# A change to a kernel

A Trainium2 kernel in Tile for eight cores. Each change is traced through the code before it is run; then its result is given, and at the end why.

## The inputs

From the reference program:

~~~python
kernel_name = 'mk_macaron_d1_jaxref_r4_7f045b'
~~~

The reference program's inputs, by name, type and shape, before any split over the cores:

~~~text
L0_attn_hidden: bfloat16 [8, 1024, 256]
L0_attn_Wk: bfloat16 [64, 256]
L0_attn_Wv: bfloat16 [64, 256]
L0_attn_Wq: bfloat16 [64, 256]
L0_attn_Wo: bfloat16 [256, 64]
L0_attn_ckw: bfloat16 [64, 4]
L0_attn_ckb: bfloat16 [64]
L0_attn_cvw: bfloat16 [64, 4]
L0_attn_cvb: bfloat16 [64]
L0_attn_cqw: bfloat16 [64, 4]
L0_attn_cqb: bfloat16 [64]
L0_attn_mW1: bfloat16 [64, 64]
L0_attn_mW2: bfloat16 [64, 64]
L0_attn_aW: bfloat16 [64, 256]
L0_attn_ab: bfloat16 [64]
L0_attn_eW: bfloat16 [64, 256]
L0_attn_eb: bfloat16 [64]
L0_attn_tW: bfloat16 [64, 256]
L0_attn_tb: bfloat16 [64]
L0_attn_norm_g: bfloat16 [256]
L0_attn_gW: bfloat16 [256, 256]
L0_attn_gb: bfloat16 [256]
L0_ffn_gate_w: bfloat16 [256, 8]
L0_ffn_w1: bfloat16 [8, 256, 1024]
L0_ffn_w2: bfloat16 [8, 1024, 256]
~~~

## The kernel

This version passes the check below. Parts that the changes do not touch are left out, as marked.

~~~python
import numpy as np
import ml_dtypes
from concourse import mybir
import concourse.bass as bass
G = [list(range(8))]
bf = mybir.dt.bfloat16
f32 = mybir.dt.float32
hf = mybir.dt.float16
i32 = mybir.dt.int32
ALU = mybir.AluOpType
ACT = mybir.ActivationFunctionType
AX = mybir.AxisListType
CAP = 320
SLOTS = 384
def input_shard_spec():
    return {
        "L0_ffn_w1": (("core_a", "core_b", "hbm"), None, None),
        "L0_ffn_w2": (("core_a", "core_b", "hbm"), None, None),
    }
def _consts():
    p = np.arange(128)[:, None]
    m = np.arange(128)[None, :]
    parts_b, parts_f, parts_h, parts_w = {}, {}, {}, {}
# ... lines 24 to 27 left out
    parts_w["itT"] = np.repeat(np.tile(np.arange(64), 16)[None, :], 128, 0)
    parts_w["rst"] = np.repeat(np.tile(np.arange(64) > 0, 8)[None, :], 128, 0)
# ... lines 30 to 44 left out
    parts_f["it8"] = np.repeat(8 - np.arange(8)[None, :], 128, 0)
    parts_f["lom"] = np.repeat(((m[:, :16]) == (p + 1) % 16)[:, None, :], 6, 1).reshape(128, 96)
    parts_f["eps"] = np.full((128, 1), 1e-5)
    parts_f["top1"] = (p < 64)
    parts_f["one64"] = np.ones((128, 64))
    def pack(parts):
        off, cols, o = {}, [], 0
        for k, v in parts.items():
            v = np.asarray(v, dtype=np.float32)
            off[k] = (o, v.shape[1])
            o += v.shape[1]
            cols.append(v)
        return np.concatenate(cols, 1), off
# ... lines 58 to 66 left out
def kernel(tc, ins, outs):
    nc = tc.nc
    V, S, P, T = nc.vector, nc.scalar, nc.gpsimd, nc.tensor
    cbn, bo, cfn, fo, coren, chn, ho, cwn, wo = _consts()
    I = {k[3:]: v for k, v in ins.items()}
# ... lines 72 to 74 left out
    with tc.sbuf_pool(name="cst", bufs=1) as cp, tc.sbuf_pool(name="wrk", bufs=2) as wp, \
            tc.sbuf_pool(name="sm", bufs=2) as sp, \
            tc.tile_pool(name="dr", bufs=1, space=bass.MemoryType.DRAM) as dp, \
            tc.psum_pool(name="ps", bufs=2) as pp:
        def ps(shape, tag, dt=f32):
            return pp.tile(shape, dt, name=tag, tag=tag, bufs={"pc": 4, "pu": 2, "po": 2}[tag])
        cbt = cp.tile([128, cbn.shape[1]], bf, name="cbt")
        cht = cp.tile([128, chn.shape[1]], hf, name="cht")
        cft = cp.tile([128, cfn.shape[1]], f32, name="cft")
        crt = cp.tile([128, 65], f32, name="crt")
        cwt = cp.tile([128, cwn.shape[1]], bf, name="cwt")
        xb = cp.tile([128, 8, 256], bf, name="xb")
        nc.sync.dma_start(out=xb[:], in_=hid[bass.ds(pid, 1)].rearrange("o (j p) d -> p (o j) d", p=128))
        nc.scalar.dma_start(out=cbt[:], in_=nc.inline_tensor(cbn, name="cb")[:, :])
        nc.scalar.dma_start(out=cht[:], in_=nc.inline_tensor(chn, name="ch")[:, :])
        nc.sync.dma_start(out=cft[:], in_=nc.inline_tensor(cfn, name="cf")[:, :])
        nc.sync.dma_start(out=crt[:], in_=nc.inline_tensor(coren, name="cr")[bass.ds(pid, 1)].rearrange("o p f -> p (o f)"))
        nc.gpsimd.dma_start(out=cwt[:], in_=nc.inline_tensor(cwn, name="cw_")[:, :])
        def cw_(k):
            o, n = wo[k]
            return cwt[:, o:o + n]
        def cb(k):
            o, n = bo[k]
            return cbt[:, o:o + n]
        def cf(k):
            o, n = fo[k]
            return cft[:, o:o + n]
        def ch(k):
            o, n = ho[k]
            return cht[:, o:o + n]
        ident = cb("ident")
        idh = ch("ident")
        gw = cp.tile([128, 2, 8], bf, name="gw")
        nc.scalar.dma_start(out=gw[:], in_=I["ffn_gate_w"].rearrange("(k p) e -> p k e", p=128))
        w1t = cp.tile([128, 2, 1024], bf, name="w1t")
        w2t = cp.tile([128, 8, 256], bf, name="w2t")
        nc.scalar.dma_start(out=w1t[:], in_=I["ffn_w1"].rearrange("o (k p) f -> p (o k) f", p=128))
        nc.scalar.dma_start(out=w2t[:], in_=I["ffn_w2"].rearrange("o (k p) d -> p (o k) d", p=128))
        wraw = cp.tile([128, 4, 256], bf, name="wraw")
# ... lines 114 to 117 left out
        cw = cp.tile([128, 2, 4], bf, name="cw")
# ... lines 119 to 121 left out
        bb = cp.tile([128, 4], bf, name="bb")
# ... lines 123 to 127 left out
        gWr = cp.tile([128, 2, 256], bf, name="gWr")
        nc.scalar.dma_start(out=gWr[:], in_=I["attn_gW"].rearrange("(k p) d -> p k d", p=128))
        Wor = cp.tile([128, 2, 64], bf, name="Wor")
        nc.scalar.dma_start(out=Wor[:], in_=I["attn_Wo"].rearrange("(k p) d -> p k d", p=128))
        ngc = cp.tile([128, 2], bf, name="ngc")
        nc.scalar.dma_start(out=ngc[:], in_=I["attn_norm_g"].rearrange("(k p) -> p k", p=128), )
        gbr = cp.tile([1, 2, 256], bf, name="gbr")
        nc.scalar.dma_start(out=gbr[:, 0, :], in_=I["attn_gb"][:].unsqueeze(0))
        nc.scalar.dma_start(out=gbr[:, 1, :], in_=I["attn_norm_g"][:].unsqueeze(0))
        mw = cp.tile([64, 2, 64], bf, name="mw")
        nc.scalar.dma_start(out=mw[:, 0, :], in_=I["attn_mW1"][:, :])
        nc.scalar.dma_start(out=mw[:, 1, :], in_=I["attn_mW2"][:, :])
        gw9 = cp.tile([128, 2, 9], bf, name="gw9")
        V.memset(gw9[:], -1.0 / 256)
        V.tensor_copy(gw9[:, :, 0:8], gw[:])
        csum = cp.tile([128, 8], f32, name="csum")
        pg = ps([128, 8], "po")
# ... lines 145 to 147 left out
        bbf = cp.tile([128, 4], f32, name="bbf")
        V.tensor_copy(bbf[:], bb[:])
        V.tensor_scalar(bbf[:, 2:3], bb[:, 2:3], 0.5, None, op0=ALU.mult)
        cwf = cp.tile([128, 2, 4], f32, name="cwf")
        V.tensor_copy(cwf[:], cw[:])
        wrh = cp.tile([128, 2, 256], hf, name="wrh")
        P.tensor_copy(wrh[:, 0, :], wraw[:, 2, :])
        P.tensor_copy(wrh[0:64, 1, :], wraw[0:64, 3, :])
        gWh = cp.tile([128, 2, 256], hf, name="gWh")
        wsc = cp.tile([128, 2, 4, 256], hf, name="wsc")
# ... lines 158 to 160 left out
        WT = cp.tile([128, 2, 10, 128], hf, name="WT")
        for k in range(2):
            for h in range(2):
                pt = ps([128, 5, 128], "po", hf)
# ... lines 165 to 178 left out
        ngf = cp.tile([128, 2], f32, name="ngf")
# ... lines 180 to 182 left out
        gWT = cp.tile([128, 2, 256], hf, name="gWT")
        pt = ps([128, 2, 2, 128], "po", hf)
# ... lines 185 to 188 left out
        gbn = cp.tile([1, 256], hf, name="gbn")
        V.tensor_tensor(gbn[:], gbr[:, 0, :], gbr[:, 1, :], op=ALU.mult)
        WoT = cp.tile([64, 256], hf, name="WoT")
        pt = ps([64, 2, 128], "po", bf)
# ... lines 193 to 195 left out
        st = cp.tile([128, 192], f32, name="st0")
        V.memset(st[:], 0.0)
        pt = ps([64, 2, 64], "po", bf)
# ... lines 199 to 203 left out
        stb = cp.tile([128, 128], hf, name="stb0")
        V.tensor_copy(stb[:], st[:, 64:192])
        stD = cp.tile([128, 2, 64], hf, name="stD0")
        V.tensor_copy(stD[:], st[:, 0:64].unsqueeze(1).to_broadcast([128, 2, 64]))
        base = cp.tile([64, 64], hf, name="base0")
        V.tensor_copy(base[:], st[0:64, 0:64])
        w2i = [cp.tile([128, 64], hf, name=f"w2i{i}") for i in range(2)]
# ... lines 211 to 213 left out
        nhalf = cp.tile([128, 8], f32, name="nhalf")
        V.memset(nhalf[:], -0.5)
        def route(xtile, n, evl, tag):
            xT = cp.tile([128, n, 2, 128], bf, name="rxT" + tag)
            pl = ps([128, n, 9], "pc")
            for h in range(0, n, 4):
                w = min(4, n - h)
                pt = ps([128, 4, 2, 128], "po", bf)
                for j in range(w):
                    for k in range(2):
                        T.transpose(pt[:, j, k, :], xtile[:, h + j, k * 128:(k + 1) * 128], ident)
                if n > 1:
                    V.tensor_copy(xT[:, h:h + w], pt[:, 0:w])
                else:
                    S.copy(xT[:, h:h + w], pt[:, 0:w])
                for j in range(w):
                    for k in range(2):
                        T.matmul(pl[:, h + j, :], xT[:, h + j, k, :], gw9[:, k, :], start=(k == 0), stop=(k == 1))
            v = sp.tile([128, n, 8], f32, name="rv" + tag)
            mx = sp.tile([128, n], f32, name="rmx" + tag)
            nmn = sp.tile([128, n], f32, name="rmn" + tag)
            V.tensor_copy(nmn[:], pl[:, :, 8])
            V.tensor_tensor(v[:], csum[:].unsqueeze(1).to_broadcast([128, n, 8]), nmn[:].unsqueeze(2).to_broadcast([128, n, 8]), op=ALU.mult)
            V.tensor_tensor(v[:], v[:], pl[:, :, 0:8], op=ALU.add)
            V.tensor_reduce(mx[:], v[:], axis=AX.X, op=ALU.max)
            V.tensor_tensor(v[:], v[:], mx[:].unsqueeze(2).to_broadcast([128, n, 8]), op=ALU.is_equal)
            V.tensor_tensor(v[:], v[:], cf("it8").unsqueeze(1).to_broadcast([128, n, 8]), op=ALU.mult)
            V.tensor_reduce(evl, v[:], axis=AX.X, op=ALU.max)
        def moe(evl, rows, tag, strided):
            eva = cp.tile([128, 64], f32, name="eva" + tag)
            with tc.collective(replica_groups=G, shared_outs=[eva[:]], sems=1) as cc:
                inc = cc.remote_dma_broadcast_einops(eva[:].rearrange("p (r f) -> p r f", r=8), evl[:], remote_sem=cc.sems[0], repeat="R p f -> S p R f")
                cc.wait_inc(cc.sems[0], inc, acquire=[eva[:]])
            mk = cp.tile([128, 64], bf, name="mk" + tag)
            V.tensor_scalar(mk[:], eva[:], crt[:, 0:1], None, op0=ALU.is_equal)
            ptot = ps([128, 64], "pc")
            T.matmul(ptot[:], cb("ones"), mk[:], start=True, stop=True)
            ppos = ps([128, 64], "pc")
            T.matmul(ppos[:], cb("tri"), mk[:], start=True, stop=True)
            incl = cp.tile([128, 65], f32, name="incl" + tag)
            V.memset(incl[:, 0:1], 0.0)
            V.tensor_tensor_scan(out=incl[:, 1:65], data0=cf("one64"), data1=ptot[:], initial=0.0, op0=ALU.mult, op1=ALU.add)
            u = cp.tile([128, 64], f32, name="u" + tag)
            V.tensor_tensor(u[:], incl[:, 0:64], ppos[:], op=ALU.add)
            posi = cp.tile([128, 64], i32, name="posi" + tag)
            V.tensor_tensor(posi[:], u[:], mk[:], op=ALU.mult)
            lo = cp.tile([128, 64], i32, name="lo" + tag)
            hi = cp.tile([128, 64], i32, name="hi" + tag)
            lob = cp.tile([128, 64], bf, name="lob" + tag)
            hib = cp.tile([128, 64], bf, name="hib" + tag)
            V.tensor_scalar(lo[:], posi[:], 15, None, op0=ALU.bitwise_and)
            V.tensor_copy(lob[:], lo[:])
            V.tensor_tensor(hib[:], posi[:], lo[:], op=ALU.subtract)
            ohh = cp.tile([128, 21, 64], bf, name="ohh" + tag)
            ohl = cp.tile([128, 2, 16, 64], bf, name="ohl" + tag)
            olo = cp.tile([128, 16, 64], bf, name="olo" + tag)
# ... lines 270 to 272 left out
            plist = ps([21, 32], "pc")
# ... lines 274 to 280 left out
            for t in range(64):
                T.matmul(plist[:], ohh[:, :, t], oll[:, :, t], start=(t == 0), stop=(t == 63))
            lst = cp.tile([21, 32], bf, name="lst" + tag)
            V.tensor_copy(lst[:], plist[:])
            pidx = ps([128, 3, 2, 16], "pc")
            sel = cb("selc").rearrange("p (c q) -> p c q", c=3)
            for c in range(3):
                T.matmul(pidx[:, c].rearrange("p a b -> p (a b)"), sel[0:21, c, :], lst[:], start=True, stop=True)
            im = cp.tile([128, 6, 16], f32, name="im" + tag)
            V.tensor_tensor(im[:], pidx[:].rearrange("p c a b -> p (c a) b"), cf("lom").rearrange("p (c b) -> p c b", b=16), op=ALU.mult)
            ir = cp.tile([128, 3, 2], f32, name="ir" + tag)
            V.tensor_reduce(ir[:].rearrange("p c a -> p (c a)"), im[:], axis=AX.X, op=ALU.add)
            gi = cp.tile([128, 3], i32, name="gi" + tag)
            if strided:
                gj = cp.tile([128, 3], i32, name="gj" + tag)
                gt = cp.tile([128, 3], i32, name="gt" + tag)
# ... lines 297 to 303 left out
            xg = cp.tile([128, 3, 256], bf, name="xg" + tag)
# ... lines 305 to 307 left out
            oh8 = cp.tile([128, 8, 64], bf, name="oh8" + tag)
            V.tensor_tensor(oh8[:], eva[:].unsqueeze(1).to_broadcast([128, 8, 64]), cf("it8").unsqueeze(2).to_broadcast([128, 8, 64]), op=ALU.is_equal)
            pt8 = ps([128, 8, 64], "pu")
            T.matmul(pt8[:].rearrange("p e t -> p (e t)"), cb("ones"), oh8[:].rearrange("p e t -> p (e t)"), start=True, stop=True)
            in8 = cp.tile([128, 8, 64], f32, name="in8" + tag)
            V.tensor_tensor_scan(out=in8[:].rearrange("p e t -> p (e t)"), data0=cw_("rst"), data1=pt8[:].rearrange("p e t -> p (e t)"), initial=0.0, op0=ALU.mult, op1=ALU.add)
            V.tensor_tensor(in8[:], in8[:], pt8[:], op=ALU.subtract)
            ohs = cp.tile([128, 8, 8], bf, name="ohs" + tag)
            exs = cp.tile([128, 8, 8], f32, name="exs" + tag)
            evs = cp.tile([128, 8], f32, name="evs" + tag)
# ... lines 318 to 325 left out
            pp8 = ps([128, 8, 8], "pu")
# ... lines 327 to 329 left out
            pos = cp.tile([128, 8], f32, name="pos" + tag)
            V.tensor_reduce(pos[:], exs[:].rearrange("p e t -> p t e"), axis=AX.X, op=ALU.add)
            ta = cp.tile([128, 8], f32, name="ta" + tag)
            tb = cp.tile([128, 8], f32, name="tb" + tag)
# ... lines 334 to 339 left out
            ri = cp.tile([128, 8], i32, name="ri" + tag)
            V.scalar_tensor_tensor(out=ri[:], in0=ta[:], scalar=1023.0, in1=pos[:], op0=ALU.add, op1=ALU.add)
            ya = dp.tile([3, 8, 128, 256], hf, name="ya" + tag)
            with tc.collective(replica_groups=G, shared_outs=[ya[:]], sems=3) as cc:
                incs = []
                for c in range(3):
                    n = 128 if c < 2 else 64
                    s6 = sp.tile([128, 6], f32, name="fs6", bufs=3)
                    mv = sp.tile([128, 2], f32, name="fmv", bufs=3)
                    rs = sp.tile([128, 1], f32, name="frs", bufs=3)
                    xn = wp.tile([128, 256], hf, name="fxn", bufs=3)
# ... lines 351 to 355 left out
                    pt = ps([128, 2, 128], "po", hf)
                    for k in range(2):
                        T.transpose(pt[:, k, 0:n], xn[0:n, k * 128:(k + 1) * 128], idh[0:n, 0:n])
                    xnT = wp.tile([128, 2, 128], hf, name="fxnT", bufs=3)
                    S.copy(xnT[:, :, 0:n], pt[:, :, 0:n])
                    pl = ps([128, 8], "pc")
                    for k in range(2):
                        T.matmul(pl[0:n], xnT[:, k, 0:n], gw[:, k, :], start=(k == 0), stop=(k == 1))
                    hT = wp.tile([128, 8, 128], hf, name="fhT", bufs=3)
                    for f4 in range(2):
                        ph = ps([128, 4, 128], "pu")
# ... lines 367 to 373 left out
                    nm = sp.tile([128, 1], f32, name="fnm", bufs=3)
                    ex = sp.tile([128, 8], f32, name="fex", bufs=3)
                    sm = sp.tile([128, 1], f32, name="fsm", bufs=3)
                    gp = sp.tile([128, 1], f32, name="fgp", bufs=3)
# ... lines 378 to 381 left out
                    py = ps([128, 256], "pc")
                    for f in range(8):
                        T.matmul(py[0:n], hT[:, f, 0:n], w2t[:, f, :], start=(f == 0), stop=(f == 7))
                    y = wp.tile([128, 256], hf, name="fy", bufs=3)
                    V.tensor_scalar(y[0:n], py[0:n], gp[0:n], None, op0=ALU.mult)
                    incs.append(cc.remote_dma_broadcast_einops(ya[c, :, 0:n, :], y[0:n], remote_sem=cc.sems[c], repeat="R p f -> S R p f"))
                for c in range(3):
                    cc.wait_inc(cc.sems[c], incs[c], acquire=[ya[:]])
            return ya[:].rearrange("c r p d -> (c r p) d"), ri
        ygz = [cp.tile([128, 256], hf, name=f"yg{i}") for i in range(16)]
        for t in ygz:
            P.memset(t[:], 0.0)
        def fetch(yrows, ri, j, k):
            P.indirect_dma_start(out=ygz[k][:], out_offset=None, in_=yrows, in_offset=bass.IndirectOffsetOnAxis(ap=ri[:, j:j + 1], axis=0), oob_is_err=False)
            return ygz[k]
        S.preload_act_table_set("natural_log_exp_and_others")
        ev1 = cp.tile([128, 8], f32, name="ev1")
        route(xb, 8, ev1[:], "a")
        yr1, ri1 = moe(ev1, hid.rearrange("b s d -> (b s) d"), "f1", False)
        x1 = cp.tile([128, 8, 256], f32, name="x1")
        hT_ = cp.tile([128, 2, 1024 + 4], hf, name="hdT")
        V.memset(hT_[:, :, 0:4], 0.0)
        spT = cp.tile([64, 1024], hf, name="spT")
        kT = cp.tile([64, 8, 128], hf, name="kT")
        av = cp.tile([128, 8, 128], hf, name="av")
        qT = cp.tile([64, 8, 128], hf, name="qT")
        qq = cp.tile([128, 8, 128], f32, name="qq")
        qAB = cp.tile([128, 8, 128], hf, name="qAB")
        kCD = cp.tile([128, 8, 2, 64], hf, name="kCD")
        kt = cp.tile([128, 8, 64], hf, name="kt")
        k2 = cp.tile([128, 8], f32, name="k2")
        Gs = cp.tile([128, 8, 128], hf, name="Gs")
        M1 = cp.tile([128, 8, 128], hf, name="M1")
        gate = cp.tile([128, 8, 256], hf, name="gate")
        Abc = cp.tile([128, 8, 128], f32, name="Abc")
        Ebc = cp.tile([128, 8, 128], f32, name="Ebc")
        D1 = cp.tile([128, 8, 128], f32, name="D1")
        AB = cp.tile([128, 8, 128], f32, name="AB")
        CD = cp.tile([128, 8, 2, 128], f32, name="CD")
        V.memset(D1[0:64], 0.0)
        zer = cp.tile([128, 128], f32, name="zer")
        V.memset(zer[:], 0.0)
        nth = cp.tile([128, 8], f32, name="nth")
        thp = cp.tile([128, 8, 128], hf, name="thp")
        for j in range(8):
            yg = fetch(yr1, ri1, j, j)
            V.tensor_tensor(x1[:, j, :], xb[:, j, :], yg[:], op=ALU.add)
            s6 = sp.tile([128, 6], f32, name="hs6")
            mv = sp.tile([128, 2], f32, name="hmv")
            rs = sp.tile([128, 1], f32, name="hrs")
            hn = wp.tile([128, 256], hf, name="hn")
# ... lines 433 to 437 left out
            pt = ps([128, 2, 128], "po", hf)
# ... lines 439 to 441 left out
        tz = cp.tile([64, 1024], f32, name="tz")
        tn = cp.tile([64, 1024], f32, name="tn")
        pth = ps([128, 8], "pc")
        for h in range(2):
            hs = slice(h * 512, (h + 1) * 512)
            pj = ps([64, 512], "pc")
# ... lines 448 to 457 left out
        def project_a(j):
            c0 = 1 + j * 128
            pk = ps([128, 128], "po")
            n = 0
            for k in range(2):
                for i in range(4):
                    T.matmul(pk[:], WT[:, k, i, :], hT_[:, k, c0 + i:c0 + i + 128], start=(n == 0), stop=(n == 7))
                    n += 1
            S.activation(kT[:, j, :], pk[0:64], ACT.Identity, bias=bbf[0:64, 0:1])
            V.tensor_scalar(av[64:128, j, :], pk[64:128], bbf[64:128, 0:1], None, op0=ALU.add)
            pq = ps([128, 128], "po")
            n = 0
            for k in range(2):
                for i in range(4):
                    T.matmul(pq[:], WT[:, k, 4 + i, :], hT_[:, k, c0 + i:c0 + i + 128], start=(n == 0), stop=(n == 7))
                    n += 1
            S.activation(qq[:, j, :], pq[:], ACT.Identity, bias=bbf[:, 1:2])
            P.tensor_copy(qT[:, j, :], qq[0:64, j, :])
            pt = ps([128, 64], "po", hf)
            T.transpose(pt[:], kT[:, j, :], idh[0:64, 0:64])
            V.tensor_copy(kt[:, j, :], pt[:])
            dm = wp.tile([128, 64], f32, name="dm")
            V.scalar_tensor_tensor(out=dm[:], in0=kt[:, j, :], scalar=1.0, in1=kt[:, j, :], op0=ALU.mult, op1=ALU.mult, accum_out=k2[:, j:j + 1])
            pg = ps([128, 256], "po")
            for k in range(2):
                T.matmul(pg[:], hT_[:, k, c0 + 3:c0 + 131], gWT[:, k, :], start=(k == 0), stop=False)
            T.matmul(pg[:], ch("ones")[0:1, :], gbn[:], start=False, stop=True)
            S.copy(gate[:, j, :], pg[:])
        def project_b(j):
            c0 = 1 + j * 128
            pae = ps([128, 128], "po")
            for k in range(2):
                T.matmul(pae[:], WT[:, k, 8, :], hT_[:, k, c0 + 3:c0 + 131], start=(k == 0), stop=(k == 1))
            S.activation(thp[:, j, :], pae[:], ACT.Tanh, bias=bbf[:, 2:3], scale=0.5)
            pA = ps([128, 2, 128], "po")
            T.matmul(pA[:, 0, :], ch("la"), thp[:, j, :], start=True, stop=True)
            T.matmul(pA[:, 1, :], ch("le"), thp[:, j, :], start=True, stop=True)
            V.tensor_scalar(Ebc[:, j, :], pA[:, 1, :], 0.45, 0.5, op0=ALU.mult, op1=ALU.add)
            V.tensor_scalar(Abc[:, j, :], pA[:, 0, :], -0.05, 0.95, op0=ALU.mult, op1=ALU.add)
            Ith = wp.tile([128, 128], f32, name="Ith")
            P.tensor_scalar(Ith[:], idh, nth[:, j:j + 1], 1.0, op0=ALU.mult, op1=ALU.mult)
            V.tensor_tensor_scan(out=CD[:, j, 1, :], data0=Ebc[:, j, :], data1=Ith[:], initial=0.0, op0=ALU.mult, op1=ALU.add)
            V.tensor_tensor_scan(out=CD[:, j, 0, :], data0=Abc[:, j, :], data1=CD[:, j, 1, :], initial=0.0, op0=ALU.mult, op1=ALU.add)
            V.tensor_tensor_scan(out=D1[64:128, j, :], data0=Ebc[64:128, j, :], data1=zer[64:128, :], initial=1.0, op0=ALU.mult, op1=ALU.add)
            V.tensor_tensor_scan(out=AB[:, j, :], data0=Abc[:, j, :], data1=D1[:, j, :], initial=cf("top1"), op0=ALU.mult, op1=ALU.add)
            V.tensor_tensor(kCD[:, j], kt[:, j, :].unsqueeze(1).to_broadcast([128, 2, 64]), CD[:, j, :, 127:128].to_broadcast([128, 2, 64]), op=ALU.mult)
            P.tensor_tensor(qAB[:, j, :], qq[:, j, :], AB[:, j, :], op=ALU.mult)
            pgm = ps([128, 128], "po")
            T.matmul(pgm[:], kT[:, j, :], qT[:, j, :], start=True, stop=True)
            V.tensor_tensor(M1[:, j, :], pgm[:], CD[:, j, 0, :], op=ALU.mult)
        def project_c(j):
            pG = ps([128, 128], "po")
            T.matmul(pG[:], kT[:, j, :], kT[:, j + 1, :], start=True, stop=True)
            S.activation(Gs[:, j, :], pG[:], ACT.Copy, scale=CD[:, j, 0, 127:128])
        x2a = dp.tile([8, 8, 128, 256], bf, name="x2a")
        x2b = cp.tile([128, 8, 256], bf, name="x2b")
        ev2 = cp.tile([128, 8], f32, name="ev2")
        project_a(0)
        project_a(1)
        S.preload_act_table_set("silu_and_others")
        project_b(0)
        project_c(0)
        dhr_p = None
        with tc.collective(replica_groups=G, shared_outs=[x2a[:]], sems=8, stream="x2") as c2:
            x2inc = []
            for j in range(8):
                kj = kT[:, j, :]
                w2 = w2i[j % 2]
                ph = ps([64, 128], "pc")
# ... lines 527 to 530 left out
                pht = ps([128, 64], "pc")
# ... lines 532 to 534 left out
                dea = wp.tile([128, 4, 64], hf, name="dea")
                S.activation(dea[:, 3, :], pht[:], ACT.Silu)
                th = wp.tile([128, 64], f32, name="th")
                S.activation(th[:], pht[:], ACT.Tanh, scale=0.5)
                wv = wp.tile([128, 64], f32, name="wv")
                V.tensor_scalar(wv[:], th[:], -0.5, 0.5, op0=ALU.mult, op1=ALU.add)
                m_ = wp.tile([128, 64], f32, name="m_")
                V.scalar_tensor_tensor(out=m_[:], in0=dea[:, 3, :], scalar=1.0, in1=wv[:], op0=ALU.subtract, op1=ALU.mult)
                pe = ps([64, 128], "pc")
                T.matmul(pe[:], w2[:], av[:, j, :], start=True, stop=True)
                eT = wp.tile([64, 128], hf, name="eT")
                V.tensor_copy(eT[:], pe[:])
                pet = ps([128, 64], "pc")
                T.matmul(pet[:], av[:, j, :], w2[:], start=True, stop=True)
                S.copy(dea[:, 2, :], pet[:])
                pd = ps([128, 64], "pc")
                T.matmul(pd[:], eT[:], stb[0:64, 64:128], start=True, stop=True)
                if j < 7:
                    Tr = wp.tile([128, 128], f32, name="Tr")
                    P.tensor_scalar(Tr[:, 0:64], ch("maskab"), AB[:, j, 127:128], 1.0, op0=ALU.mult, op1=ALU.mult)
                    P.tensor_scalar(Tr[:, 64:128], ch("maske"), D1[:, j, 127:128], 1.0, op0=ALU.mult, op1=ALU.mult)
                    pb = ps([64, 64], "pc")
                    T.matmul(pb[:], Tr[:, 0:64], st[:, 0:64], start=True, stop=True)
                    base = wp.tile([64, 64], hf, name="base")
                    S.copy(base[:], pb[:])
                n3 = sp.tile([128, 4], f32, name="n3")
                dm = wp.tile([128, 3, 64], f32, name="dmm")
# ... lines 562 to 566 left out
                ss = sp.tile([128, 1], f32, name="ss")
                V.tensor_scalar(ss[:], n3[:, 0:1], n3[:, 3:4], 25.0, op0=ALU.add, op1=ALU.max)
                rr = sp.tile([128, 1], f32, name="rr")
                P.tensor_tensor(rr[:], ss[:], nhalf[:, 0:1], op=ALU.pow)
                dhr = wp.tile([128, 4, 64], hf, name="dhr")
                V.tensor_scalar(dhr[:], dea[:], rr[:], None, op0=ALU.mult)
                stb_o, stD_o = stb, stD
                if j < 7:
                    aCD = wp.tile([128, 2, 64], hf, name="aCD")
                    eCD = wp.tile([128, 2, 64], hf, name="eCD")
# ... lines 577 to 579 left out
                    puA = ps([128, 128], "pu")
# ... lines 581 to 584 left out
                    stb = wp.tile([128, 128], hf, name="stb")
                    V.tensor_copy(stb[:], puA[:])
                    st_n = wp.tile([128, 192], f32, name="st")
                    S.copy(st_n[:, 64:192], puA[:])
                    puB = ps([128, 64], "pu")
                    T.matmul(puB[:], Tr[:], st[:, 0:64], start=True, stop=False)
                    T.matmul(puB[:], kCD[:, j].rearrange("p a b -> p (a b)"), dhr[:, 0, :], start=False, stop=True)
                    stD = wp.tile([128, 2, 64], hf, name="stD")
# ... lines 593 to 596 left out
                phq = ps([128, 128], "po")
                T.matmul(phq[:], stD_o[:].rearrange("p a b -> p (a b)"), qAB[:, j, :], start=True, stop=False)
                T.matmul(phq[:], dhr[:, 0:2, :].rearrange("p a b -> p (a b)"), M1[:, j, :], start=False, stop=True)
                zT = wp.tile([128, 128], hf, name="zT")
                S.activation(zT[:], phq[:], ACT.Silu)
                zAB = wp.tile([128, 128], hf, name="zAB")
                P.tensor_tensor(zAB[:], zT[:], AB[:, j, :], op=ALU.mult)
                pH = ps([128, 128], "po")
                T.matmul(pH[:], av[0:64, j, :], zT[0:64, :], start=True, stop=True)
                M2 = wp.tile([128, 128], hf, name="M2")
                V.tensor_tensor(M2[:], pH[:], CD[:, j, 0, :], op=ALU.mult)
                pr = ps([64, 128], "po")
                T.matmul(pr[:], stb_o[:, 0:64], zAB[:], start=True, stop=False)
                T.matmul(pr[:], dhr[:, 2, :], M2[:], start=False, stop=True)
                rT = wp.tile([64, 128], hf, name="rT")
                S.copy(rT[:], pr[:])
                po = ps([128, 256], "po")
                T.matmul(po[:], rT[:], WoT[:], start=True, stop=True)
                sq = wp.tile([128, 256], bf, name="sq")
                so = sp.tile([128, 1], f32, name="so")
# ... lines 617 to 619 left out
                og = wp.tile([128, 256], f32, name="og")
# ... lines 621 to 625 left out
                if j < 6:
                    project_a(j + 2)
                    project_c(j + 1)
                route(x2b[:, j:j + 1, :], 1, ev2[:, j:j + 1], "b")
            for j in range(8):
                c2.wait_inc(c2.sems[j], x2inc[j], acquire=[x2a[:]])
        S.preload_act_table_set("natural_log_exp_and_others")
        yr2, ri2 = moe(ev2, x2a[:].rearrange("j r p d -> (j r p) d"), "f2", True)
        xf = cp.tile([128, 8, 256], bf, name="xf")
        nc.sync.dma_start(out=xf[:], in_=x2a[bass.ds(pid, 1)].rearrange("o r p d -> p (o r) d"))
        xo = cp.tile([128, 8, 256], bf, name="xo")
        oa = dp.tile([8, 8, 128, 256], bf, name="oa")
        with tc.collective(replica_groups=G, shared_outs=[oa[:]], sems=8, stream="out") as c3:
            oinc = []
            for i in range(8):
                yg = fetch(yr2, ri2, i, 8 + i)
                V.tensor_tensor(xo[:, i, :], xf[:, i, :], yg[:], op=ALU.add)
                oinc.append(c3.remote_dma_broadcast_einops(oa[i], xo[:, i, :], remote_sem=c3.sems[i], repeat="R p f -> S R p f"))
            for i in range(8):
                c3.wait_inc(c3.sems[i], oinc[i], acquire=[oa[i]])
                (nc.sync if i % 2 else nc.scalar).dma_start(out=out[i].rearrange("(j p) d -> j p d", p=128), in_=oa[i])
~~~

## The check

Each version is built for the chip and then run in the instruction-level simulator with its race detector on. The run must end, and the outputs must be finite and agree with the reference within bounds. A version can fail by a data race, a semaphore race, a deadlock, NaN or inf, wrong values, a read of memory that it has not written, or a refusal by the build. The simulator fills memory that was never written with NaN and refuses most reads of bytes that still belong to an earlier tile. Tile gives a tile its slot at its first write; tiles of one tag take their slots in the order in which the code first writes them, while other ready work may be reordered; a deadlock over slots is found when the kernel is built.

## Change 1, to the kernel above

~~~diff
--- before.py
+++ after.py
@@ -44,6 +44,7 @@
     parts_f["pcol"] = p
     parts_f["it8"] = np.repeat(8 - np.arange(8)[None, :], 128, 0)
     parts_f["lom"] = np.repeat(((m[:, :16]) == (p + 1) % 16)[:, None, :], 6, 1).reshape(128, 96)
+    parts_f["c95"] = np.full((128, 1), 0.95)
     parts_f["eps"] = np.full((128, 1), 1e-5)
     parts_f["top1"] = (p < 64)
     parts_f["one64"] = np.ones((128, 64))
@@ -77,7 +78,7 @@
             tc.tile_pool(name="dr", bufs=1, space=bass.MemoryType.DRAM) as dp, \
             tc.psum_pool(name="ps", bufs=2) as pp:
         def ps(shape, tag, dt=f32):
-            return pp.tile(shape, dt, name=tag, tag=tag, bufs={"pc": 4, "pu": 2, "po": 2}[tag])
+            return pp.tile(shape, dt, name=tag, tag=tag, bufs={"pc": 3, "pu": 2, "po": 2, "pp": 1}[tag])
         cbt = cp.tile([128, cbn.shape[1]], bf, name="cbt")
         cht = cp.tile([128, chn.shape[1]], hf, name="cht")
         cft = cp.tile([128, cfn.shape[1]], f32, name="cft")
@@ -215,10 +216,10 @@
         V.memset(nhalf[:], -0.5)
         def route(xtile, n, evl, tag):
             xT = cp.tile([128, n, 2, 128], bf, name="rxT" + tag)
-            pl = ps([128, n, 9], "pc")
+            pl = ps([128, n, 9], "pp")
             for h in range(0, n, 4):
                 w = min(4, n - h)
-                pt = ps([128, 4, 2, 128], "po", bf)
+                pt = ps([128, 4, 2, 128], "pp" if n == 1 else "po", bf)
                 for j in range(w):
                     for k in range(2):
                         T.transpose(pt[:, j, k, :], xtile[:, h + j, k * 128:(k + 1) * 128], ident)
@@ -239,34 +240,39 @@
             V.tensor_tensor(v[:], v[:], mx[:].unsqueeze(2).to_broadcast([128, n, 8]), op=ALU.is_equal)
             V.tensor_tensor(v[:], v[:], cf("it8").unsqueeze(1).to_broadcast([128, n, 8]), op=ALU.mult)
             V.tensor_reduce(evl, v[:], axis=AX.X, op=ALU.max)
+        shared = {}
+        def mt(shape, dt, name):
+            if name not in shared:
+                shared[name] = cp.tile(shape, dt, name=name)
+            return shared[name]
         def moe(evl, rows, tag, strided):
-            eva = cp.tile([128, 64], f32, name="eva" + tag)
+            eva = mt([128, 64], f32, "eva")
             with tc.collective(replica_groups=G, shared_outs=[eva[:]], sems=1) as cc:
                 inc = cc.remote_dma_broadcast_einops(eva[:].rearrange("p (r f) -> p r f", r=8), evl[:], remote_sem=cc.sems[0], repeat="R p f -> S p R f")
                 cc.wait_inc(cc.sems[0], inc, acquire=[eva[:]])
-            mk = cp.tile([128, 64], bf, name="mk" + tag)
+            mk = mt([128, 64], bf, "mk")
             V.tensor_scalar(mk[:], eva[:], crt[:, 0:1], None, op0=ALU.is_equal)
             ptot = ps([128, 64], "pc")
             T.matmul(ptot[:], cb("ones"), mk[:], start=True, stop=True)
             ppos = ps([128, 64], "pc")
             T.matmul(ppos[:], cb("tri"), mk[:], start=True, stop=True)
-            incl = cp.tile([128, 65], f32, name="incl" + tag)
+            incl = mt([128, 65], f32, "incl")
             V.memset(incl[:, 0:1], 0.0)
             V.tensor_tensor_scan(out=incl[:, 1:65], data0=cf("one64"), data1=ptot[:], initial=0.0, op0=ALU.mult, op1=ALU.add)
-            u = cp.tile([128, 64], f32, name="u" + tag)
+            u = mt([128, 64], f32, "u")
             V.tensor_tensor(u[:], incl[:, 0:64], ppos[:], op=ALU.add)
-            posi = cp.tile([128, 64], i32, name="posi" + tag)
+            posi = mt([128, 64], i32, "posi")
             V.tensor_tensor(posi[:], u[:], mk[:], op=ALU.mult)
-            lo = cp.tile([128, 64], i32, name="lo" + tag)
-            hi = cp.tile([128, 64], i32, name="hi" + tag)
-            lob = cp.tile([128, 64], bf, name="lob" + tag)
-            hib = cp.tile([128, 64], bf, name="hib" + tag)
+            lo = mt([128, 64], i32, "lo")
+            hi = mt([128, 64], i32, "hi")
+            lob = mt([128, 64], bf, "lob")
+            hib = mt([128, 64], bf, "hib")
             V.tensor_scalar(lo[:], posi[:], 15, None, op0=ALU.bitwise_and)
             V.tensor_copy(lob[:], lo[:])
             V.tensor_tensor(hib[:], posi[:], lo[:], op=ALU.subtract)
-            ohh = cp.tile([128, 21, 64], bf, name="ohh" + tag)
-            ohl = cp.tile([128, 2, 16, 64], bf, name="ohl" + tag)
-            olo = cp.tile([128, 16, 64], bf, name="olo" + tag)
+            ohh = mt([128, 21, 64], bf, "ohh")
+            ohl = mt([128, 2, 16, 64], bf, "ohl")
+            olo = mt([128, 16, 64], bf, "olo")
             ith = cw_("ith").rearrange("p (a t) -> p a t", a=21)
             itl = cw_("itl").rearrange("p (a t) -> p a t", a=16)
             itT = cw_("itT").rearrange("p (a t) -> p a t", a=16)
@@ -280,20 +286,20 @@
             oll = ohl[:].rearrange("p a l t -> p (a l) t")
             for t in range(64):
                 T.matmul(plist[:], ohh[:, :, t], oll[:, :, t], start=(t == 0), stop=(t == 63))
-            lst = cp.tile([21, 32], bf, name="lst" + tag)
+            lst = mt([21, 32], bf, "lst")
             V.tensor_copy(lst[:], plist[:])
             pidx = ps([128, 3, 2, 16], "pc")
             sel = cb("selc").rearrange("p (c q) -> p c q", c=3)
             for c in range(3):
                 T.matmul(pidx[:, c].rearrange("p a b -> p (a b)"), sel[0:21, c, :], lst[:], start=True, stop=True)
-            im = cp.tile([128, 6, 16], f32, name="im" + tag)
+            im = mt([128, 6, 16], f32, "im")
             V.tensor_tensor(im[:], pidx[:].rearrange("p c a b -> p (c a) b"), cf("lom").rearrange("p (c b) -> p c b", b=16), op=ALU.mult)
-            ir = cp.tile([128, 3, 2], f32, name="ir" + tag)
+            ir = mt([128, 3, 2], f32, "ir")
             V.tensor_reduce(ir[:].rearrange("p c a -> p (c a)"), im[:], axis=AX.X, op=ALU.add)
-            gi = cp.tile([128, 3], i32, name="gi" + tag)
+            gi = mt([128, 3], i32, "gi")
             if strided:
-                gj = cp.tile([128, 3], i32, name="gj" + tag)
-                gt = cp.tile([128, 3], i32, name="gt" + tag)
+                gj = mt([128, 3], i32, "gj")
+                gt = mt([128, 3], i32, "gt")
                 V.tensor_copy(gt[:], ir[:, :, 1])
                 V.tensor_scalar(gj[:], gt[:], 7, None, op0=ALU.bitwise_and)
                 V.tensor_scalar(gt[:], gt[:], 3, None, op0=ALU.arith_shift_right)
@@ -301,20 +307,20 @@
                 V.scalar_tensor_tensor(out=gi[:], in0=gt[:], scalar=128.0, in1=ir[:, :, 0], op0=ALU.mult, op1=ALU.add)
             else:
                 V.scalar_tensor_tensor(out=gi[:], in0=ir[:, :, 1], scalar=128.0, in1=ir[:, :, 0], op0=ALU.mult, op1=ALU.add)
-            xg = cp.tile([128, 3, 256], bf, name="xg" + tag)
+            xg = mt([128, 3, 256], bf, "xg")
             for c in range(3):
                 n = 128 if c < 2 else 64
                 P.indirect_dma_start(out=xg[0:n, c, :], out_offset=None, in_=rows, in_offset=bass.IndirectOffsetOnAxis(ap=gi[0:n, c:c + 1], axis=0))
-            oh8 = cp.tile([128, 8, 64], bf, name="oh8" + tag)
+            oh8 = mt([128, 8, 64], bf, "oh8")
             V.tensor_tensor(oh8[:], eva[:].unsqueeze(1).to_broadcast([128, 8, 64]), cf("it8").unsqueeze(2).to_broadcast([128, 8, 64]), op=ALU.is_equal)
             pt8 = ps([128, 8, 64], "pu")
             T.matmul(pt8[:].rearrange("p e t -> p (e t)"), cb("ones"), oh8[:].rearrange("p e t -> p (e t)"), start=True, stop=True)
-            in8 = cp.tile([128, 8, 64], f32, name="in8" + tag)
+            in8 = mt([128, 8, 64], f32, "in8")
             V.tensor_tensor_scan(out=in8[:].rearrange("p e t -> p (e t)"), data0=cw_("rst"), data1=pt8[:].rearrange("p e t -> p (e t)"), initial=0.0, op0=ALU.mult, op1=ALU.add)
             V.tensor_tensor(in8[:], in8[:], pt8[:], op=ALU.subtract)
-            ohs = cp.tile([128, 8, 8], bf, name="ohs" + tag)
-            exs = cp.tile([128, 8, 8], f32, name="exs" + tag)
-            evs = cp.tile([128, 8], f32, name="evs" + tag)
+            ohs = mt([128, 8, 8], bf, "ohs")
+            exs = mt([128, 8, 8], f32, "exs")
+            evs = mt([128, 8], f32, "evs")
             if strided:
                 V.tensor_copy(evs[:], eva[:].rearrange("p (i c) -> p c i", c=8)[:, bass.ds(pid, 1), :].rearrange("p o i -> p (o i)"))
                 V.tensor_copy(ohs[:], oh8[:].rearrange("p e (i c) -> p e c i", c=8)[:, :, bass.ds(pid, 1), :].rearrange("p e o i -> p e (o i)"))
@@ -327,17 +333,17 @@
             T.matmul(pp8[:].rearrange("p e t -> p (e t)"), cb("tri"), ohs[:].rearrange("p e t -> p (e t)"), start=True, stop=True)
             V.tensor_tensor(exs[:], exs[:], pp8[:], op=ALU.add)
             V.tensor_tensor(exs[:], exs[:], ohs[:], op=ALU.mult)
-            pos = cp.tile([128, 8], f32, name="pos" + tag)
+            pos = mt([128, 8], f32, "pos")
             V.tensor_reduce(pos[:], exs[:].rearrange("p e t -> p t e"), axis=AX.X, op=ALU.add)
-            ta = cp.tile([128, 8], f32, name="ta" + tag)
-            tb = cp.tile([128, 8], f32, name="tb" + tag)
+            ta = mt([128, 8], f32, "ta")
+            tb = mt([128, 8], f32, "tb")
             V.tensor_scalar(ta[:], pos[:], 128.5, 896.0, op0=ALU.is_gt, op1=ALU.mult)
             V.tensor_scalar(tb[:], pos[:], 256.5, 896.0, op0=ALU.is_gt, op1=ALU.mult)
             V.tensor_tensor(ta[:], ta[:], tb[:], op=ALU.add)
             V.tensor_scalar(tb[:], pos[:], CAP + 0.5, 1.0e6, op0=ALU.is_gt, op1=ALU.mult)
             V.tensor_tensor(ta[:], ta[:], tb[:], op=ALU.add)
             V.scalar_tensor_tensor(out=ta[:], in0=evs[:], scalar=-128.0, in1=ta[:], op0=ALU.mult, op1=ALU.add)
-            ri = cp.tile([128, 8], i32, name="ri" + tag)
+            ri = mt([128, 8], i32, "ri")
             V.scalar_tensor_tensor(out=ri[:], in0=ta[:], scalar=1023.0, in1=pos[:], op0=ALU.add, op1=ALU.add)
             ya = dp.tile([3, 8, 128, 256], hf, name="ya" + tag)
             with tc.collective(replica_groups=G, shared_outs=[ya[:]], sems=3) as cc:
@@ -413,16 +419,41 @@
         Gs = cp.tile([128, 8, 128], hf, name="Gs")
         M1 = cp.tile([128, 8, 128], hf, name="M1")
         gate = cp.tile([128, 8, 256], hf, name="gate")
-        Abc = cp.tile([128, 8, 128], f32, name="Abc")
-        Ebc = cp.tile([128, 8, 128], f32, name="Ebc")
-        D1 = cp.tile([128, 8, 128], f32, name="D1")
+        D1 = cp.tile([128, 2, 128], f32, name="D1")
         AB = cp.tile([128, 8, 128], f32, name="AB")
         CD = cp.tile([128, 8, 2, 128], f32, name="CD")
         V.memset(D1[0:64], 0.0)
         zer = cp.tile([128, 128], f32, name="zer")
         V.memset(zer[:], 0.0)
         nth = cp.tile([128, 8], f32, name="nth")
-        thp = cp.tile([128, 8, 128], hf, name="thp")
+        def project_a(j):
+            c0 = 1 + j * 128
+            pk = ps([128, 128], "pu")
+            n = 0
+            for k in range(2):
+                for i in range(4):
+                    T.matmul(pk[:], WT[:, k, i, :], hT_[:, k, c0 + i:c0 + i + 128], start=(n == 0), stop=(n == 7))
+                    n += 1
+            S.activation(kT[:, j, :], pk[0:64], ACT.Identity, bias=bbf[0:64, 0:1])
+            V.tensor_scalar(av[64:128, j, :], pk[64:128], bbf[64:128, 0:1], None, op0=ALU.add)
+            pq = ps([128, 128], "pu")
+            n = 0
+            for k in range(2):
+                for i in range(4):
+                    T.matmul(pq[:], WT[:, k, 4 + i, :], hT_[:, k, c0 + i:c0 + i + 128], start=(n == 0), stop=(n == 7))
+                    n += 1
+            S.activation(qq[:, j, :], pq[:], ACT.Identity, bias=bbf[:, 1:2])
+            P.tensor_copy(qT[:, j, :], qq[0:64, j, :])
+            pt = ps([128, 64], "pp", hf)
+            T.transpose(pt[:], kT[:, j, :], idh[0:64, 0:64])
+            V.tensor_copy(kt[:, j, :], pt[:])
+            dm = wp.tile([128, 64], f32, name="dm")
+            V.scalar_tensor_tensor(out=dm[:], in0=kt[:, j, :], scalar=1.0, in1=kt[:, j, :], op0=ALU.mult, op1=ALU.mult, accum_out=k2[:, j:j + 1])
+            pg = ps([128, 256], "po")
+            for k in range(2):
+                T.matmul(pg[:], hT_[:, k, c0 + 3:c0 + 131], gWT[:, k, :], start=(k == 0), stop=False)
+            T.matmul(pg[:], ch("ones")[0:1, :], gbn[:], start=False, stop=True)
+            S.copy(gate[:, j, :], pg[:])
         for j in range(8):
             yg = fetch(yr1, ri1, j, j)
             V.tensor_tensor(x1[:, j, :], xb[:, j, :], yg[:], op=ALU.add)
@@ -439,6 +470,7 @@
             for k in range(2):
                 T.transpose(pt[:, k, :], hn[:, k * 128:(k + 1) * 128], idh)
             S.copy(hT_[:, :, 4 + j * 128:4 + (j + 1) * 128], pt[:])
+            project_a(j)
         tz = cp.tile([64, 1024], f32, name="tz")
         tn = cp.tile([64, 1024], f32, name="tn")
         pth = ps([128, 8], "pc")
@@ -455,68 +487,39 @@
             for j in range(h * 4, h * 4 + 4):
                 T.matmul(pth[:, j:j + 1], spT[:, j * 128:(j + 1) * 128], ch("ones")[0:64, 0:1], start=True, stop=True)
         V.tensor_scalar(nth[:], pth[:], -0.1 / 64, None, op0=ALU.mult)
-        def project_a(j):
-            c0 = 1 + j * 128
-            pk = ps([128, 128], "po")
-            n = 0
-            for k in range(2):
-                for i in range(4):
-                    T.matmul(pk[:], WT[:, k, i, :], hT_[:, k, c0 + i:c0 + i + 128], start=(n == 0), stop=(n == 7))
-                    n += 1
-            S.activation(kT[:, j, :], pk[0:64], ACT.Identity, bias=bbf[0:64, 0:1])
-            V.tensor_scalar(av[64:128, j, :], pk[64:128], bbf[64:128, 0:1], None, op0=ALU.add)
-            pq = ps([128, 128], "po")
-            n = 0
-            for k in range(2):
-                for i in range(4):
-                    T.matmul(pq[:], WT[:, k, 4 + i, :], hT_[:, k, c0 + i:c0 + i + 128], start=(n == 0), stop=(n == 7))
-                    n += 1
-            S.activation(qq[:, j, :], pq[:], ACT.Identity, bias=bbf[:, 1:2])
-            P.tensor_copy(qT[:, j, :], qq[0:64, j, :])
-            pt = ps([128, 64], "po", hf)
-            T.transpose(pt[:], kT[:, j, :], idh[0:64, 0:64])
-            V.tensor_copy(kt[:, j, :], pt[:])
-            dm = wp.tile([128, 64], f32, name="dm")
-            V.scalar_tensor_tensor(out=dm[:], in0=kt[:, j, :], scalar=1.0, in1=kt[:, j, :], op0=ALU.mult, op1=ALU.mult, accum_out=k2[:, j:j + 1])
-            pg = ps([128, 256], "po")
-            for k in range(2):
-                T.matmul(pg[:], hT_[:, k, c0 + 3:c0 + 131], gWT[:, k, :], start=(k == 0), stop=False)
-            T.matmul(pg[:], ch("ones")[0:1, :], gbn[:], start=False, stop=True)
-            S.copy(gate[:, j, :], pg[:])
         def project_b(j):
             c0 = 1 + j * 128
-            pae = ps([128, 128], "po")
+            thp = wp.tile([128, 128], hf, name="thp")
+            Abc = wp.tile([128, 128], f32, name="Abc")
+            Ebc = wp.tile([128, 128], f32, name="Ebc")
+            pae = ps([128, 128], "pp")
             for k in range(2):
                 T.matmul(pae[:], WT[:, k, 8, :], hT_[:, k, c0 + 3:c0 + 131], start=(k == 0), stop=(k == 1))
-            S.activation(thp[:, j, :], pae[:], ACT.Tanh, bias=bbf[:, 2:3], scale=0.5)
-            pA = ps([128, 2, 128], "po")
-            T.matmul(pA[:, 0, :], ch("la"), thp[:, j, :], start=True, stop=True)
-            T.matmul(pA[:, 1, :], ch("le"), thp[:, j, :], start=True, stop=True)
-            V.tensor_scalar(Ebc[:, j, :], pA[:, 1, :], 0.45, 0.5, op0=ALU.mult, op1=ALU.add)
-            V.tensor_scalar(Abc[:, j, :], pA[:, 0, :], -0.05, 0.95, op0=ALU.mult, op1=ALU.add)
+            S.activation(thp[:], pae[:], ACT.Tanh, bias=bbf[:, 2:3], scale=0.5)
+            pA = ps([128, 4, 128], "pp")
+            T.matmul(pA[:, 0, :], ch("la"), thp[:], start=True, stop=True)
+            T.matmul(pA[:, 1, :], ch("le"), thp[:], start=True, stop=True)
+            T.matmul(pA[:, 2, :], kT[:, j, :], qT[:, j, :], start=True, stop=True)
+            if j < 7:
+                T.matmul(pA[:, 3, :], kT[:, j, :], kT[:, j + 1, :], start=True, stop=True)
+            V.tensor_scalar(Ebc[:], pA[:, 1, :], 0.45, 0.5, op0=ALU.mult, op1=ALU.add)
+            S.activation(Abc[:], pA[:, 0, :], ACT.Identity, scale=-0.05, bias=cf("c95"))
             Ith = wp.tile([128, 128], f32, name="Ith")
             P.tensor_scalar(Ith[:], idh, nth[:, j:j + 1], 1.0, op0=ALU.mult, op1=ALU.mult)
-            V.tensor_tensor_scan(out=CD[:, j, 1, :], data0=Ebc[:, j, :], data1=Ith[:], initial=0.0, op0=ALU.mult, op1=ALU.add)
-            V.tensor_tensor_scan(out=CD[:, j, 0, :], data0=Abc[:, j, :], data1=CD[:, j, 1, :], initial=0.0, op0=ALU.mult, op1=ALU.add)
-            V.tensor_tensor_scan(out=D1[64:128, j, :], data0=Ebc[64:128, j, :], data1=zer[64:128, :], initial=1.0, op0=ALU.mult, op1=ALU.add)
-            V.tensor_tensor_scan(out=AB[:, j, :], data0=Abc[:, j, :], data1=D1[:, j, :], initial=cf("top1"), op0=ALU.mult, op1=ALU.add)
+            V.tensor_tensor_scan(out=CD[:, j, 1, :], data0=Ebc[:], data1=Ith[:], initial=0.0, op0=ALU.mult, op1=ALU.add)
+            V.tensor_tensor_scan(out=CD[:, j, 0, :], data0=Abc[:], data1=CD[:, j, 1, :], initial=0.0, op0=ALU.mult, op1=ALU.add)
+            V.tensor_tensor(M1[:, j, :], pA[:, 2, :], CD[:, j, 0, :], op=ALU.mult)
+            if j < 7:
+                S.activation(Gs[:, j, :], pA[:, 3, :], ACT.Copy, scale=CD[:, j, 0, 127:128])
+            V.tensor_tensor_scan(out=D1[64:128, j % 2, :], data0=Ebc[64:128, :], data1=zer[64:128, :], initial=1.0, op0=ALU.mult, op1=ALU.add)
+            V.tensor_tensor_scan(out=AB[:, j, :], data0=Abc[:], data1=D1[:, j % 2, :], initial=cf("top1"), op0=ALU.mult, op1=ALU.add)
             V.tensor_tensor(kCD[:, j], kt[:, j, :].unsqueeze(1).to_broadcast([128, 2, 64]), CD[:, j, :, 127:128].to_broadcast([128, 2, 64]), op=ALU.mult)
             P.tensor_tensor(qAB[:, j, :], qq[:, j, :], AB[:, j, :], op=ALU.mult)
-            pgm = ps([128, 128], "po")
-            T.matmul(pgm[:], kT[:, j, :], qT[:, j, :], start=True, stop=True)
-            V.tensor_tensor(M1[:, j, :], pgm[:], CD[:, j, 0, :], op=ALU.mult)
-        def project_c(j):
-            pG = ps([128, 128], "po")
-            T.matmul(pG[:], kT[:, j, :], kT[:, j + 1, :], start=True, stop=True)
-            S.activation(Gs[:, j, :], pG[:], ACT.Copy, scale=CD[:, j, 0, 127:128])
         x2a = dp.tile([8, 8, 128, 256], bf, name="x2a")
         x2b = cp.tile([128, 8, 256], bf, name="x2b")
         ev2 = cp.tile([128, 8], f32, name="ev2")
-        project_a(0)
-        project_a(1)
         S.preload_act_table_set("silu_and_others")
         project_b(0)
-        project_c(0)
         dhr_p = None
         with tc.collective(replica_groups=G, shared_outs=[x2a[:]], sems=8, stream="x2") as c2:
             x2inc = []
@@ -552,7 +555,7 @@
                 if j < 7:
                     Tr = wp.tile([128, 128], f32, name="Tr")
                     P.tensor_scalar(Tr[:, 0:64], ch("maskab"), AB[:, j, 127:128], 1.0, op0=ALU.mult, op1=ALU.mult)
-                    P.tensor_scalar(Tr[:, 64:128], ch("maske"), D1[:, j, 127:128], 1.0, op0=ALU.mult, op1=ALU.mult)
+                    P.tensor_scalar(Tr[:, 64:128], ch("maske"), D1[:, j % 2, 127:128], 1.0, op0=ALU.mult, op1=ALU.mult)
                     pb = ps([64, 64], "pc")
                     T.matmul(pb[:], Tr[:, 0:64], st[:, 0:64], start=True, stop=True)
                     base = wp.tile([64, 64], hf, name="base")
@@ -623,10 +626,7 @@
                 x2inc.append(c2.remote_dma_broadcast_einops(x2a[j], x2b[:, j, :], remote_sem=c2.sems[j], repeat="R p f -> S R p f"))
                 if j < 7:
                     project_b(j + 1)
-                if j < 6:
-                    project_a(j + 2)
-                    project_c(j + 1)
-                route(x2b[:, j:j + 1, :], 1, ev2[:, j:j + 1], "b")
+                    route(x2b[:, j:j + 1, :], 1, ev2[:, j:j + 1], "b")
             for j in range(8):
                 c2.wait_inc(c2.sems[j], x2inc[j], acquire=[x2a[:]])
         S.preload_act_table_set("natural_log_exp_and_others")
@@ -634,13 +634,13 @@
         xf = cp.tile([128, 8, 256], bf, name="xf")
         nc.sync.dma_start(out=xf[:], in_=x2a[bass.ds(pid, 1)].rearrange("o r p d -> p (o r) d"))
         xo = cp.tile([128, 8, 256], bf, name="xo")
-        oa = dp.tile([8, 8, 128, 256], bf, name="oa")
+        oa = cp.tile([128, 8, 8, 256], bf, name="oa")
         with tc.collective(replica_groups=G, shared_outs=[oa[:]], sems=8, stream="out") as c3:
             oinc = []
             for i in range(8):
                 yg = fetch(yr2, ri2, i, 8 + i)
                 V.tensor_tensor(xo[:, i, :], xf[:, i, :], yg[:], op=ALU.add)
-                oinc.append(c3.remote_dma_broadcast_einops(oa[i], xo[:, i, :], remote_sem=c3.sems[i], repeat="R p f -> S R p f"))
+                oinc.append(c3.remote_dma_broadcast_einops(oa[:, i], xo[:, i, :], remote_sem=c3.sems[i], repeat="R p f -> S p R f"))
             for i in range(8):
-                c3.wait_inc(c3.sems[i], oinc[i], acquire=[oa[i]])
-                (nc.sync if i % 2 else nc.scalar).dma_start(out=out[i].rearrange("(j p) d -> j p d", p=128), in_=oa[i])
+                c3.wait_inc(c3.sems[i], oinc[i], acquire=[oa[:, i]])
+                (nc.sync if i % 2 else nc.scalar).dma_start(out=out[i].rearrange("(j p) d -> p j d", p=128), in_=oa[:, i])
~~~

### Trace

1. Diff hunks in order.
   - `parts_f["c95"]`: new [128,1] fp32 constant.
   - `ps`: tag counts become pc 3, pu 2, po 2, pp 1.
   - `route`: `pl` moves to "pp". `pt` moves to "pp" when n is 1, else stays on "po".
   - `moe`: working tiles come from `mt`, one tile per name, used by both calls.
   - `Abc`, `Ebc`, `thp` become rotating `wp` tiles. `D1` shrinks to [128,2,128].
   - `project_a` is defined earlier, uses pu/pu/pp/po, and runs inside the load loop for j = 0..7.
   - `project_b`: `pA` becomes [128,4,128] on "pp" and absorbs the `pgm` and `pG` products. `project_c` is gone.
   - `Tr` reads `D1[:, j % 2, 127:128]`.
   - Tail of the main loop: `project_a(j + 2)` and `project_c(j + 1)` are removed, and the `route` line is indented one level further.
   - `oa` becomes an SBUF tile [128,8,8,256], with its broadcast and store patterns changed.

2. `c95`. `pack` computes offsets from the dictionary, so later entries shift consistently. `S.activation(Abc[:], pA[:, 0, :], ACT.Identity, scale=-0.05, bias=cf("c95"))` reads fp32 PSUM on ScalarE with a [128,1] bias and writes SBUF. That computes -0.05·x + 0.95, the same as the old VectorE form, and `cft` is loaded by DMA at the start.

3. PSUM count. 3 + 2 + 2 + 1 = 8 banks. Among the widest tiles are `pA`, 4·128·4 = 2048 bytes, and the bf16 `pt` [128,4,2,128], also 2048 bytes. Each is one bank, so the budget is exactly filled.

4. Does one "pp" slot deadlock inside `route` at n = 1? `pl = ps([128, n, 9], "pp")` is called first, but the slot goes to the first write. The transposes into `pt` write first, `S.copy(xT[:, h:h + w], pt[:, 0:w])` is its last reader, and only then does the matmul write `pl`. `pl` ends at the two VectorE reads. With n = 8, `pt` is on "po" and `pl` alone holds "pp". No cycle arises.

5. The "pp" slot in `project_b`. `pae` is written, the Tanh reads it, then `pA` is first written using `thp`. That chain is sequential. `pA` is released by the reads for `Ebc`, `Abc`, `M1` and `Gs`. None of them needs another "pp" tile. The `project_a` transpose is released by `V.tensor_copy(kt[:, j, :], pt[:])`.

6. Four `start=True` groups share the `pA` bank. Each group is a single matmul into its own 128 columns. The Trainium skill says `first_mm` clears written bits and not data, so finished columns keep their values. ScalarE and VectorE read the same bank, and Tile orders same-bank accesses of two engines within one tile.

7. Does `project_a(j)` in the load loop read ahead of `hT_`? The highest column is 1 + 128j + 3 + 128 = 132 + 128j, exclusive. `S.copy` writes 4 + 128j up to 132 + 128j just before. At j = 0 the lowest column is 1, inside the memset 0..3. At j = 3 the range ends at 516, and at j = 7 at 1028, the tile width. `WT`, `bbf`, `gWT` and `gbn` are produced earlier.

8. With all eight blocks of `kT` ready, `project_b(j)` may use `kT[:, j + 1, :]` for j < 7. At j = 7 that matmul and the `Gs` read are both guarded, so `pA[:, 3]` is not read unwritten. `nth` is written before `project_b(0)`.

9. Does the two-deep `D1` lose data? `V.memset(D1[0:64], 0.0)` covers both slices of the top half. Iteration j = 0 reads slice 0 for `Tr` before `project_b(1)` writes slice 1. At j = 3 `Tr` reads slice 1, then `project_b(4)` writes slice 0, last read by `Tr` at j = 2. Tile tracks that write after read. At j = 7 `Tr` is not built.

10. Shared `moe` tiles. `eva`, `ri` and the rest are written again in the second call after the first call's readers, which Tile tracks as accesses to one tile. `gj` and `gt` exist only when `strided`. `ri1` is consumed by the first eight fetches before the second call rewrites it. `eva` is declared in `shared_outs` of the collective that fills it in each call, and the "x2" exchange lies between the two uses.

11. The three "pc" slots in the main loop. The order is `ph`, `pht`, `pe`, `pet`, `pd`, `pb`. `pe` ends at `eT`, `pet` at `S.copy`, `pht` at Silu and Tanh. The readers of `ph` and `pd` are partly left out. The printed readers show no need for four tiles at once.

12. The indented `route`. Now `if j < 7:` guards both `project_b(j + 1)` and `route(x2b[:, j:j + 1, :], 1, ev2[:, j:j + 1], "b")`. At j = 0 column 0 of `ev2` is written by the final `V.tensor_reduce(evl, ...)`. At j = 3 column 3 is written, and at j = 6 column 6. At j = 7 the guard is false, so no call is made. Is column 7 written elsewhere? `ev2` is created by `cp.tile([128, 8], f32, name="ev2")`, with no memset shown, and the only other printed use is `moe(ev2, ...)`. Nothing in the printed code writes it.

13. The reader follows at once. In `moe`, `cc.remote_dma_broadcast_einops(eva[:].rearrange("p (r f) -> p r f", r=8), evl[:], ...)` sends all eight columns, with f = 8 and r = 8. Column 7 of each core's `ev2` is therefore a source of the DMA, on every core and every schedule. Its bytes were never written under this name and are NaN-filled or belong to an earlier tile. Downstream, every eighth entry of `eva` is bad, which would spoil `evs`, `ta` and `ri`, but the source read comes first.

14. `oa` in SBUF. It takes 8·8·256·2 = 32768 bytes per partition. Freed are 4096 + 4096 + 3072 + 2048 bytes, plus one copy of the `moe` tiles, and `wp` grows by 2560. The net growth is a few KiB, and the total cannot be formed because constants and tiles are left out. Broadcast `oa[:, i]` with "S p R f" is [128,8,256], matching `out[i]` viewed as "p j d". Each store follows its own `wait_inc`.

15. Weighing. Steps 2 to 11 turn up no fault. A space refusal is possible but not shown. The certain fault is the missing eighth `route` call: `ev2[:, 7:8]` is read by the second expert-id broadcast without a writer. The forecast is a failure as a read of unwritten memory; NaN further on would be the same fault seen later.

Verdict before the run: it reads memory that it has not written, or goes out of bounds (chance of passing: 3 in 100).

### Result

The version read memory that it had not written, or went out of bounds.

~~~text
concourse.bass_interp.WorkerFailure: Worker process crashed during simulation: 2 (exit code 1), 3 (exit code 1), 4 (exit code 1), 5 (exit code 1), 6 (exit code 1), 7 (exit code 1)
Worker 2 raised RuntimeError: Attempt to read data for sbuf tensor ev2_1122 (id: 183) accessed memory that's partially uninitialized
(The other workers' errors are in this exception's `raised`, and on stderr.)
~~~

## Trying a fix

Steps 12 and 13 found this fault. The message names `ev2_1122` as partially uninitialized: it is the [128, 8] tile `ev2`, whose column 7 lost its writer when the `route` call went under `if j < 7:`. The repair must supply that eighth call, so the call returns to the loop's own level.

~~~diff
--- before.py
+++ after.py
@@ -627,5 +627,5 @@
                 if j < 7:
                     project_b(j + 1)
-                    route(x2b[:, j:j + 1, :], 1, ev2[:, j:j + 1], "b")
+                route(x2b[:, j:j + 1, :], 1, ev2[:, j:j + 1], "b")
             for j in range(8):
                 c2.wait_inc(c2.sems[j], x2inc[j], acquire=[x2a[:]])
~~~

With the call outside the guard, columns 0 to 7 of `ev2` are each written before the second `moe` broadcasts them. The eighth call takes the single "pp" slot twice in turn, first `pt` and then `pl`, as the seven others do, and adds no new tag. What remains open is a second fault that the first hid, in the reused `eva` or in `oa` as an SBUF destination. The build already accepted the space total. Chance of passing: 87 in 100.

The patched version passed the check.

The run confirms the cause: with `route` called for all eight j, the check passes; the patched version was not run on a chip. The patch cures the fault, since column 7 receives its computed value rather than a filler. It gives up only the guard on that call and keeps the rest of the change. A call for j = 7 placed after the loop and before `moe(ev2, ...)` would serve as well. The other hunks passed together, so none is proven alone.

## Why change 1 failed

The rule comes from the check's text: a version can fail by a read of memory that it has not written, and here no instruction writes the slice `ev2[:, 7:8]`. Before the change the call to `route` stood at the level of the loop body, so each trip wrote its own column and the allocation needed no memset.

The values on a chip would be unreliable as well, though this is not run: the code supplies no expert number for the eighth token block of each core, so stale bytes would enter `eva`, from which the dispatch list is computed.

The trace in hindsight. Steps 12 and 13 decided it, with the right cause, and they hold. Step 11 rested on left-out readers of `ph` and `pd`, step 14 on a total that cannot be formed. The patched version settles both doubts in the build and simulator: it keeps the same tags, shared tiles and SBUF `oa`.

To carry over. When a call that fills one column per trip is moved under a guard on the loop index, count the columns written against the columns the later reader takes.
